# A change to a kernel

A Trainium2 kernel in Tile for eight cores. Each change is traced through the code before it is run; then its result is given, and at the end why.

## The inputs

From the reference program:

~~~python
kernel_name = 'mk_rec_standalone_d1_rec_9f20fc'
def setup_float32(seed: int = 0):
    np.random.seed(seed)
    _w = jnp.asarray
    def _rec_inputs():
        import jax
        import jax.numpy as jnp
        _rk = jax.random.key(0)
        r_sparse_embedding = -9.29491e-06 + 0.100016 * jax.random.normal(jax.random.fold_in(_rk, 1), (1024, 39, 64), jnp.float32)
        return r_sparse_embedding
    r_sparse_embedding = _rec_inputs()
    def _L0_rec_setup():
        import jax, jax.numpy as jnp
        import numpy as np
        B, F, E = (2048, 39, 64)
        HID = [64, 64, 64]
        def _cin_layer(Xk, X0, W, b):
            O = W.shape[0]
            Hk, Fdim = (Xk.shape[1], X0.shape[1])
            Wr = W.reshape(O, Hk, Fdim)
            return jnp.einsum('bhe,bfe,ohf->boe', Xk, X0, Wr) + b[None, :, None]
        key = jax.random.key(0)
        ks = jax.random.split(key, 10)
        x = jax.random.normal(ks[0], (B, F, E), dtype=jnp.float32) * 0.1
        in0, in12 = (F * F, F * HID[0])
        W0 = jax.random.normal(ks[1], (HID[0], in0), dtype=jnp.float32) * 0.02
        b0 = jnp.zeros((HID[0],), dtype=jnp.float32)
        W1 = jax.random.normal(ks[2], (HID[1], in12), dtype=jnp.float32) * 0.02
        b1 = jnp.zeros((HID[1],), dtype=jnp.float32)
        W2 = jax.random.normal(ks[3], (HID[2], in12), dtype=jnp.float32) * 0.02
        b2 = jnp.zeros((HID[2],), dtype=jnp.float32)
        fc_w = jax.random.normal(ks[4], (1, sum(HID)), dtype=jnp.float32) * 0.05
        fc_b = jnp.zeros((1,), dtype=jnp.float32)
        return {'sparse_embedding': x, 'W0': W0, 'b0': b0, 'W1': W1, 'b1': b1, 'W2': W2, 'b2': b2, 'fc_w': fc_w, 'fc_b': fc_b}
    _L0_rec_all = _L0_rec_setup()
    _L0_rec_in = {k: v for k, v in _L0_rec_all.items() if k in ('W0', 'b0', 'W1', 'b1', 'W2', 'b2', 'fc_w', 'fc_b', )}
    del _L0_rec_all
    return {
        "r_sparse_embedding": r_sparse_embedding,
        "L0_rec_W0": _L0_rec_in["W0"],
        "L0_rec_b0": _L0_rec_in["b0"],
        "L0_rec_W1": _L0_rec_in["W1"],
        "L0_rec_b1": _L0_rec_in["b1"],
        "L0_rec_W2": _L0_rec_in["W2"],
        "L0_rec_b2": _L0_rec_in["b2"],
        "L0_rec_fc_w": _L0_rec_in["fc_w"],
        "L0_rec_fc_b": _L0_rec_in["fc_b"],
    }
def setup_inputs():
    return {k: jnp.asarray(v).astype(jnp.bfloat16) for k, v in setup_float32(0).items()}
~~~

## The kernel

This version passes the check below.

~~~python
import concourse.bass as bass
from concourse import mybir
from concourse.masks import make_identity
BF = mybir.dt.bfloat16
F32 = mybir.dt.float32
MUL = mybir.AluOpType.mult
ADD = mybir.AluOpType.add
AF = mybir.ActivationFunctionType
AX = mybir.AxisListType
F, E, H = 39, 64, 64
NB = 128
N = NB * E
CH = [1024, 1024, 2048, 2048, 2048]
C0 = [sum(CH[:i]) for i in range(len(CH))]
SUB = [(c, o, min(1024, w)) for c, w in enumerate(CH) for o in range(0, w, 1024)]
NS = len(SUB)
SH = [(0, 0, 0), (22, 28, 34), (7, 16, 25), (3, 18, 33)]
PAIRS = [(0, 1), (1, 2), (0, 2), (0, 3), (1, 3), (2, 3)]
ONES = float.fromhex("0x1.007f00p+0")
R3 = 3 * F
XR = 78
def pack_runs(i, k):
    pos = []
    for j in range(3):
        d, a = (SH[k][j] - SH[i][j]) % F, SH[i][j]
        if d > 19:
            d, a = F - d, SH[k][j]
        pos.append((d, a))
    (d0, a0), (d1, a1), (d2, a2) = pos
    if d1 - d0 == d2 - d1 and a1 - a0 == a2 - a1:
        return [(0, 3, d0, a0, d1 - d0, a1 - a0)]
    if (d1 - d0) * 77 + a1 - a0 >= 0:
        return [(0, 2, d0, a0, d1 - d0, a1 - a0), (2, 1, d2, a2, 0, 0)]
    return [(0, 1, d0, a0, 0, 0), (1, 2, d1, a1, d2 - d1, a2 - a1)]
def input_shard_spec():
    return {"r_sparse_embedding": (("core_a", "core_b", "hbm"), None, None)}
def kernel(tc, ins, outs):
    nc = tc.nc
    x = ins["r_sparse_embedding"]
    W0, W1, W2 = ins["L0_rec_W0"], ins["L0_rec_W1"], ins["L0_rec_W2"]
    b0, b1, b2 = ins["L0_rec_b0"], ins["L0_rec_b1"], ins["L0_rec_b2"]
    fcw_d, fcb_d = ins["L0_rec_fc_w"], ins["L0_rec_fc_b"]
    out = outs[0]
    xv = x.rearrange("b f e -> f b e")
    xds = [nc.dram_tensor(f"xd{c}", [XR, w], BF) for c, w in enumerate(CH)]
    def xrows(c, dims, first):
        w = CH[c]
        return bass.AP(tensor=xds[c][:].tensor, offset=first * w, ap=[[s * w, n] for s, n in dims] + [[1, w]])
    with (
        tc.sbuf_pool(name="const", bufs=1) as cp,
        tc.sbuf_pool(name="res", bufs=1) as rp,
        tc.sbuf_pool(name="work", bufs=3) as wp,
        tc.sbuf_pool(name="prods", bufs=4) as qp_,
        tc.psum_pool(name="ps", bufs=7) as pp,
        tc.psum_pool(name="pf", bufs=1) as pf,
        tc.manual_schedule(),
    ):
        V, G, A, SP = nc.vector, nc.gpsimd, nc.scalar, nc.sync
        T = [rp.tile([128, 4, w], BF, name=f"T{c}") for c, w in enumerate(CH)]
        Y = rp.tile([115, N // 2], BF, name="Y")
        PQ = cp.tile([NB, 12, E], BF, name="PQ")
        pd = nc.dram_tensor("pd", [12, N], BF)
        def ones(eng, ap):
            eng.memset(ap.bitcast(F32), ONES)
        def xcols(c):
            return xv[:, C0[c] // E : (C0[c] + CH[c]) // E, :]
        def x_xd(c):
            for r in (0, F):
                SP.dma_start(out=xds[c][r : r + F, :].rearrange("f (b e) -> f b e", e=E), in_=xcols(c))
        def x_T(c):
            SP.dma_start(out=T[c][0:F, 0, :].rearrange("f (b e) -> f b e", e=E), in_=xcols(c))
        def T_xd(c, lo=0, hi=2048):
            src = T[c][0:F, 0, lo:hi]
            w, n = CH[c], hi - lo
            SP.dma_start(
                out=bass.AP(tensor=xds[c][:].tensor, offset=lo, ap=[[w, F], [F * w, 2], [1, n]]),
                in_=bass.AP(tensor=src.tensor, offset=src.offset, ap=[[src.ap[0][0], F], [0, 2], [1, n]]),
            )
        def xd_T(c, i, lo, hi):
            w = CH[c]
            def src(dims, first):
                return bass.AP(
                    tensor=xds[c][:].tensor, offset=first * w + lo, ap=[[k * w, n] for k, n in dims] + [[1, hi - lo]]
                )
            if i == 4:
                SP.dma_start(out=T[c][R3:128, 0:3, lo:hi], in_=src([(1, 11), (13, 3)], 0))
            elif i == 0 and c > 1:
                SP.dma_start(out=T[c][F:R3, 0, lo:hi], in_=src([(0, 2), (1, F)], 0))
            else:
                q = SH[i]
                SP.dma_start(out=T[c][0:R3, i, lo:hi], in_=src([(q[1] - q[0], 3), (1, F)], q[0]))
        def x_PQ(h):
            b = slice(64 * h, 64 * h + 64)
            SP.dma_start(
                out=PQ[b, 0:6, :].rearrange("b (i k) e -> b i (k e)", k=2),
                in_=bass.AP(
                    tensor=x[:, :, :].tensor, offset=(64 * h * F + 11) * E, ap=[[F * E, 64], [13 * E, 3], [1, 2 * E]]
                ),
            )
        def prod_pq(h):
            s = slice(64 * h, 64 * h + 64)
            for lo, hi, b in ((0, 4, 2), (4, 6, 0)):
                G.tensor_tensor(PQ[s, 6 + lo : 6 + hi, :], PQ[s, lo:hi, :], PQ[s, b : b + hi - lo, :], MUL)
        def PQ_pd(k, n=1):
            SP.dma_start(
                out=pd[:, 2048 * k : 2048 * (k + n)].rearrange("r (b e) -> b r e", e=E), in_=PQ[32 * k : 32 * (k + n)]
            )
        def pd_Y(k, n=1, eng=SP):
            for p in range(2):
                src = pd[:, 2048 * k : 2048 * (k + n)].rearrange("r (k p n) -> p r k n", p=2, n=1024)[p]
                r = 64 * p + F
                eng.dma_start(
                    out=Y[r : r + 12, 1024 * k : 1024 * (k + n)].rearrange("r (k n) -> r k n", n=1024), in_=src
                )
        w0f = cp.tile([H, F * F], BF, name="w0f")
        w2f = cp.tile([128, H * F // 2], BF, name="w2f")
        w1f = cp.tile([H, H * F], BF, name="w1f")
        fcw = cp.tile([128, 3], BF, name="fcw")
        bv = cp.tile([128, 3], BF, name="bv")
        fcb = cp.tile([1, 1], BF, name="fcb")
        warm_in = cp.tile([128, 512], BF, name="warm_in")
        V.memset(warm_in[:], 0.0)
        warm_ps = pp.tile([128, 512], F32, name="warm_ps", tag="a")
        def spin(n, cols=512):
            for _ in range(n):
                nc.tensor.matmul(warm_ps[:, 0:cols], lhsT=warm_in[:, 0:128], rhs=warm_in[:, 0:cols], start=True, stop=True)
        spin(9)
        x_xd(0)
        SP.dma_start(out=w0f[:], in_=W0[:, :])
        SP.dma_start(
            out=w2f[:], in_=bass.AP(tensor=W2[:, :].tensor, offset=0, ap=[[H * F // 2, 2], [H * F, H], [1, H * F // 2]])
        )
        SP.dma_start(out=w1f[:], in_=W1[:, :])
        for h in range(2):
            G.dma_start(
                out=fcw[H * h : H * h + H, :], in_=fcw_d[:, :].rearrange("a (l o) -> o (a l)", o=H),
                allow_slow_non_contiguous=True,
            )
        G.dma_start(out=bv[:, 0:1], in_=bass.AP(tensor=b0[:].tensor, offset=0, ap=[[0, 2], [1, H], [1, 1]]))
        G.dma_start(out=bv[0:H, 1:2], in_=b1[:].unsqueeze(1))
        G.dma_start(out=bv[0:H, 2:3], in_=b2[:].unsqueeze(1))
        G.dma_start(out=fcb[:], in_=fcb_d[:].unsqueeze(1))
        warm = cp.tile([1, 2], F32, name="warm")
        V.memset(warm[:], 1.0)
        A.activation(warm[0:1, 0:1], warm[0:1, 1:2], AF.Square)
        ident = cp.tile([128, 128], BF, name="ident")
        PWq = cp.tile([H, 7, 128], BF, name="PWq")
        PWr = cp.tile([H, 7, 128], BF, name="PWr")
        Z = cp.tile([128, 95], BF, name="Z")
        V.memset(Z[:], 0.0)
        V.memset(PWq[:, 3:7, :], 0.0)
        V.memset(PWr[:, 6, :], 0.0)
        ones(V, T[0][96:128, 3, :])
        sel = cp.tile([128, 2], BF, name="sel")
        V.memset(sel[:], 0.0)
        V.memset(sel[0:64, 0:1], 1.0)
        V.memset(sel[64:128, 1:2], 1.0)
        self_ = cp.tile([128, 2], F32, name="self_")
        V.tensor_copy(self_[:], sel[:])
        VV = cp.tile([H, R3], BF, name="VV")
        V.memset(VV[:], 0.0)
        make_identity(nc, ident[:])
        ones(V, T[1][96:128, 3, :])
        rest = [T[c][96:128, 3, o : o + 1024] for c in range(2, len(CH)) for o in range(0, CH[c], 1024)]
        for a in rest[:3]:
            ones(G, a)
        xd_T(0, 0, 0, 1024)
        xd_T(0, 4, 0, 1024)
        xd_T(0, 1, 0, 1024)
        xd_T(0, 2, 0, 1024)
        x_xd(1)
        x_T(2)
        xd_T(0, 3, 0, 1024)
        x_PQ(0)
        xd_T(1, 0, 0, 1024)
        xd_T(1, 4, 0, 1024)
        T_xd(2, 0, 1024)
        xd_T(1, 1, 0, 1024)
        xd_T(1, 2, 0, 1024)
        T_xd(2, 1024, 2048)
        xd_T(1, 3, 0, 1024)
        xd_T(2, 0, 0, 1024)
        xd_T(2, 4, 0, 1024)
        xd_T(2, 1, 0, 1024)
        xd_T(2, 2, 0, 1024)
        w1t = cp.tile([H, F, H], BF, name="w1t")
        w1v = w1f[:].rearrange("h (k f) -> h f k", f=F)
        G.tensor_copy(w1t[:, 24:39, :], w1v[:, 24:39, :])
        def make_D(S, D, cpy):
            st, pitch, o0 = S[:].tensor, S[:].ap[0][0], S[:].offset
            V.tensor_tensor(
                D[:, :, 0:39],
                bass.AP(tensor=st, offset=o0 + 1, ap=[[pitch, H], [1, 19], [60, 39]]),
                bass.AP(tensor=st, offset=o0 + 59, ap=[[pitch, H], [59, 19], [60, 39]]),
                ADD,
            )
            cpy(D[:, :, 39:77], D[:, :, 0:38])
        def pack(S, D, PW, lin, engs):
            st, pitch, o0 = S[:].tensor, S[:].ap[0][0], S[:].offset
            dt, dp, d0 = D[:].tensor, D[:].ap[0][0], D[:].offset
            cps = []
            for t, (i, k) in enumerate(PAIRS):
                for j, n, d, a, sd, sa in pack_runs(i, k):
                    cps.append(
                        (
                            PW[:, t, F * j : F * (j + n)].rearrange("h (j f) -> h j f", f=F),
                            bass.AP(
                                tensor=dt, offset=d0 + (d - 1) * 77 + a, ap=[[dp, H], [sd * 77 + sa, n], [1, F]]
                            ),
                        )
                    )
            c13 = d0 + 12 * 77
            cps.append((PW[:, 0:3, R3:128], bass.AP(tensor=dt, offset=c13, ap=[[dp, H], [13, 3], [1, 11]])))
            wt, wp_, w6 = PW[:].tensor, PW[:].ap[0][0], PW[:].offset + 6 * 128
            def twice(col, step, dims, src, first, sdims):
                return (
                    bass.AP(tensor=wt, offset=w6 + col, ap=[[wp_, H], [step, 2]] + dims),
                    bass.AP(tensor=src.tensor, offset=src.offset + first, ap=[src.ap[0], [0, 2]] + sdims),
                )
            cps.append(twice(45, 64, [[2, 3], [1, 2]], D[:], 12 * 77 + 11, [[13, 3], [1, 2]]))
            cps.append(twice(0, 64, [[1, F]], S[:], 0, [[60, F]]))
            if lin:
                ln = o0 + 58
                cps.append((PW[:, 3:6, R3:128], bass.AP(tensor=st, offset=ln, ap=[[pitch, H], [13 * 59, 3], [59, 11]])))
                cps.append(twice(39, 64, [[2, 3], [1, 2]], S[:], 58 + 11 * 59, [[13 * 59, 3], [59, 2]]))
            for n, (o, i) in enumerate(cps):
                e = engs[n % len(engs)]
                (e.copy if e is A else e.tensor_copy)(o, i)
        def transpose_w(PW, L, name, cpy):
            ps = pw[name]
            for t in range(7):
                nc.tensor.transpose(ps[:, t, :], PW[:, t, :], ident[0:H, 0:H])
            cpy(L[:], ps[:])
        pw = {}
        Lq = cp.tile([128, 7, H], BF, name="Lq")
        Lr = cp.tile([128, 7, H], BF, name="Lr")
        Dq = cp.tile([H, 19, 77], BF, name="Dq")
        Dr = cp.tile([H, 19, 77], BF, name="Dr")
        Sq = cp.tile([H, 58, 59], BF, name="Sq")
        Sr = cp.tile([H, 58, 59], BF, name="Sr")
        w0v = w0f[:].rearrange("o (f g) -> o f g", g=F)
        V.tensor_copy(Z[0:H, 31:32], fcw[0:H, 2:3])
        V.tensor_copy(Z[H:128, 63:64], fcw[H:128, 2:3])
        Vx = cp.tile([H, 59], BF, name="Vx")
        V.tensor_copy(Vx[:, 58:59], fcw[0:H, 1:2])
        bias = cp.tile([128, 2], F32, name="bias")
        V.tensor_copy(bias[:, 1:2], fcw[:, 0:1])
        A.copy(Sq[:, 0:39, 39:58], w0v[:, :, 0:19])
        V.tensor_copy(Sq[:, 0:39, 0:39], w0v)
        V.tensor_copy(bias[:, 0:1], bv[:, 0:1])
        V.tensor_copy(Sq[:, 39:58, 0:39], Sq[:, 0:19, 0:39])
        make_D(Sq, Dq, V.tensor_copy)
        pack(Sq, Dq, PWq, False, [V])
        vp = pp.tile([H, F], F32, name="vp", tag="a")
        for h in range(H // 2):
            nc.tensor.matmul(
                vp[:], lhsT=Z[:, 31 - h : 95 - h], rhs=w2f[:, F * h : F * h + F], start=h == 0, stop=h == H // 2 - 1
            )
        A.copy(Vx[:, 0:39], vp[:])
        A.copy(Vx[:, 39:58], vp[:, 0:19])
        A.copy(w1t[:, 8:24, :], w1v[:, 8:24, :])
        P, ps, sb = {}, {}, {}
        fy = pf.tile([128, 64 + NB], F32, name="fy")
        fin, yp = fy[:, 0:64], fy[0:1, 64 : 64 + NB]
        cvec = cp.tile([R3, 1], BF, name="cvec")
        kst = cp.tile([1, 1], F32, name="kst")
        khl = cp.tile([1, 2, 128], BF, name="khl")
        one64 = cp.tile([1, 64], BF, name="one64")
        V.memset(khl[:], 0.0)
        V.memset(one64[:], 1.0)
        nc.tensor.matmul(fin, lhsT=warm_in[:, 0:128], rhs=warm_in[:, 0:64], start=True, stop=False)
        def order(s):
            return (0, 1, 2, 3, 4, 5) if s in (1, 2, 3, 5) else (1, 2, 0, 3, 4, 5)
        def vec(s, ts=None):
            ts = ts or order(s)
            c, o, w = SUB[s]
            if s not in P:
                P[s] = qp_.tile([128, 6, 1024], BF, name="P")
            for n in ts:
                i, k = PAIRS[n]
                e = G if n == {0: 0, 1: 5, 6: 5}.get(s) else V
                cuts = [(e, 0, w)]
                if s in (2, 3, 4, 5) and n == 5:
                    cuts = [(G, 0, w // 2), (V, w // 2, w)]
                for e, a, z in cuts:
                    e.tensor_tensor(P[s][:, n, a:z], T[c][:, i, o + a : o + z], T[c][:, k, o + a : o + z], MUL)
        def squares(s):
            c, o, w = SUB[s]
            r = 64 * (s % 2)
            A.activation(Y[r : r + F, s // 2 * 1024 : s // 2 * 1024 + w], T[c][0:F, 0, o : o + w], AF.Square)
        started = set()
        def bank(nm, s):
            if (nm, s) not in ps:
                ps[nm, s] = pp.tile([128, 512], F32, name="m" + nm, tag="a")
            return ps[nm, s]
        def mm(s, nm, ts=None, last=False):
            c, o, w = SUB[s]
            hw = w // 2
            L = Lq if nm == "q" else Lr
            p = bank(nm, s)
            for n in ts or order(s):
                st = (nm, s) not in started
                started.add((nm, s))
                for hf in range(2):
                    nc.tensor.matmul(
                        p[64 * hf : 64 * hf + 64, 0:hw], lhsT=L[:, n, :], rhs=P[s][:, n, hf * hw : hf * hw + hw],
                        start=st, stop=last and n == 5,
                    )
        def mm2(s, last=False):
            for n in order(s):
                mm(s, "q", [n], last)
                mm(s, "r", [n], last)
        def half_passes(k, rparts=None):
            for nm, L in (("q", Lq), ("r", Lr)):
                for s in (2 * k, 2 * k + 1):
                    hw, st = 512, ("q", s) not in started if nm == "q" else ("r", s) not in started
                    started.add((nm, s))
                    rows = slice(64 * (s % 2), 64 * (s % 2) + 51)
                    parts = rparts if rparts and s % 2 and nm == "r" else [(bank(nm, s), 0, hw)]
                    for p, a, n in parts:
                        for hf in range(2):
                            y = 1024 * k + hf * hw + a
                            nc.tensor.matmul(
                                p[64 * hf : 64 * hf + 64, 0:n], lhsT=L[rows, 6, :], rhs=Y[rows, y : y + n],
                                start=st, stop=not st,
                            )
        def linear(s):
            c, o, w = SUB[s]
            for k in range(w // 128):
                b = (C0[c] + o) // 128 + k
                a = o + 128 * k
                nc.tensor.matmul(fin[:, b : b + 1], lhsT=T[c][0:R3, 0, a : a + 128], rhs=cvec[:], start=False, stop=False)
        def evac(s, nm):
            hw = SUB[s][2] // 2
            sb[nm, s] = wp.tile([128, 512], BF, name="s" + nm)
            k = 0 if nm == "q" else 1
            A.activation(sb[nm, s][:, 0:hw], ps[nm, s][:, 0:hw], AF.Identity, bias=bias[:, k : k + 1])
        def prod(s, eng):
            hw = SUB[s][2] // 2
            sb["p", s] = qp_.tile([128, 512], BF, name="pr")
            eng.tensor_tensor(sb["p", s][:, 0:hw], sb["q", s][:, 0:hw], sb["r", s][:, 0:hw], MUL)
        def finish(s, p=None, ks=None, m=128):
            c, o, w = SUB[s]
            p = p or sb["p", s]
            for k in ks or range(w // 256):
                b = (C0[c] + o) // 128 + k
                for r in range(0, 128, m):
                    nc.tensor.matmul(
                        fin[r : r + m, b : b + w // 256 + 1 : w // 256],
                        lhsT=p[:, 128 * k + r : 128 * k + r + m], rhs=sel[:], start=False, stop=False,
                    )
        def qmm(g):
            n = min(8, F - 8 * g)
            qp = pp.tile([H, 8, 59], F32, name=f"qp{g}", tag="a")
            for i in range(n):
                nc.tensor.matmul(qp[:, i, :], lhsT=w1t[:, 8 * g + i, :] if g else w1v[:, i, :], rhs=Vx[:], start=True, stop=True)
            (V.tensor_copy if g == 2 else A.copy)(Sr[:, 8 * g : 8 * g + n, :], qp[:, 0:n, :])
        for nm in "qr":
            pw[nm] = pp.tile([128, 7, H], BF, name="pw" + nm, tag="a")
        cb = pp.tile([R3, 2], F32, name="cb", tag="a")
        qmm(0)
        qmm(1)
        G.tensor_copy(Sr[:, 39:55, 0:39], Sr[:, 0:16, 0:39])
        qmm(2)
        G.tensor_copy(Sr[:, 55:58, 0:39], Sr[:, 16:19, 0:39])
        G.tensor_copy(
            bass.AP(tensor=VV[:].tensor, offset=VV[:].offset, ap=[VV[:].ap[0], [78, 2], [1, F]]),
            bass.AP(tensor=Vx[:].tensor, offset=Vx[:].offset, ap=[Vx[:].ap[0], [0, 2], [1, F]]),
        )
        qmm(3)
        qmm(4)
        transpose_w(PWq, Lq, "q", A.copy)
        squares(0)
        vec(0, [0, 1])
        make_D(Sr, Dr, V.tensor_copy)
        for a in rest[3:]:
            ones(G, a)
        pack(Sr, Dr, PWr, True, [V, A])
        vec(0, [2, 3, 4, 5])
        spin(2)
        mm(0, "q", [1])
        spin(3)
        transpose_w(PWr, Lr, "r", A.copy)
        mm(0, "q", [0, 2])
        mm(0, "r", [1, 0, 2])
        for n in (3, 4, 5):
            mm(0, "q", [n])
            mm(0, "r", [n])
        squares(1)
        fcbf = cp.tile([1, 1], F32, name="fcbf")
        G.tensor_copy(fcbf[:], fcb[:])
        prod_pq(0)
        vec(1)
        PQ_pd(0, 2)
        pd_Y(0, 2, eng=G)
        xd_T(2, 3, 0, 1024)
        x_T(3)
        xd_T(2, 4, 1024, 2048)
        xd_T(2, 0, 1024, 2048)
        xd_T(2, 1, 1024, 2048)
        xd_T(2, 2, 1024, 2048)
        T_xd(3, 0, 1024)
        xd_T(2, 3, 1024, 2048)
        x_T(4)
        T_xd(3, 1024, 2048)
        x_PQ(1)
        xd_T(3, 4, 0, 1024)
        mm2(1)
        nc.tensor.matmul(cb[:, 0:1], lhsT=VV[:], rhs=bv[0:H, 1:2], start=True, stop=True)
        nc.tensor.matmul(cb[0:1, 1:2], lhsT=bv[0:H, 1:2], rhs=fcw[0:H, 1:2], start=True, stop=False)
        nc.tensor.matmul(cb[0:1, 1:2], lhsT=bv[0:H, 2:3], rhs=fcw[0:H, 2:3], start=False, stop=True)
        A.copy(cvec[:], cb[:, 0:1])
        vec(2)
        V.tensor_tensor(cvec[64:R3, :], cb[64:R3, 0:1], cvec[64:R3, :], mybir.AluOpType.subtract)
        A.activation(kst[:], cb[0:1, 1:2], AF.Identity, bias=fcbf[0:1, 0:1], scale=float(E))
        V.tensor_copy(khl[:, 0, 0:128:64], kst[:].to_broadcast([1, 2]))
        V.tensor_tensor(khl[:, 1, 0:128:64], kst[:].to_broadcast([1, 2]), khl[:, 0, 0:128:64], mybir.AluOpType.subtract)
        squares(2)
        vec(3)
        squares(3)
        prod_pq(1)
        xd_T(3, 1, 0, 1024)
        for i in (2, 0):
            xd_T(3, i, 0, 1024)
        T_xd(4, 0, 1024)
        xd_T(3, 3, 0, 1024)
        xd_T(3, 4, 1024, 2048)
        for i in (0, 1, 2):
            xd_T(3, i, 1024, 2048)
        PQ_pd(2, 2)
        xd_T(3, 3, 1024, 2048)
        T_xd(4, 1024, 2048)
        xd_T(4, 4, 0, 1024)
        xd_T(4, 1, 0, 1024)
        pd_Y(2, 2)
        xd_T(4, 2, 0, 1024)
        xd_T(4, 0, 0, 1024)
        xd_T(4, 3, 0, 1024)
        xd_T(4, 4, 1024, 2048)
        for i in (1, 2, 0, 3):
            xd_T(4, i, 1024, 2048)
        mm2(2)
        for i in range(2):
            nc.tensor.matmul(fin, lhsT=khl[:, i, :], rhs=one64[:], start=False, stop=False)
        linear(0)
        linear(1)
        half_passes(0)
        mm(3, "q", [0, 1, 2])
        mm(3, "r", [0, 1, 2])
        for n in (3, 4, 5):
            mm(3, "q", [n])
            mm(3, "r", [n])
        for s in (0, 1):
            evac(s, "q")
            evac(s, "r")
        prod(0, G)
        vec(4)
        half_passes(1)
        linear(2)
        linear(3)
        squares(4)
        for s in (2, 3):
            evac(s, "q")
            evac(s, "r")
        prod(1, G)
        prod(2, G)
        vec(5)
        squares(5)
        prod(3, G)
        mm2(4)
        vec(6)
        squares(6)
        mm2(5)
        half_passes(2)
        linear(4)
        linear(5)
        for k in range(4):
            finish(k)
        for s in (4, 5):
            evac(s, "q")
            evac(s, "r")
        squares(7)
        vec(7)
        prod(4, G)
        prod(5, G)
        mm2(6)
        s = 7
        parts = [(0, 256), (256, 128), (384, 64), (448, 64)]
        bank("q", s)
        rs = [pp.tile([128, 512], F32, name="mr", tag="a") for _ in parts]
        half_passes(3, [(rs[h], a, n) for h, (a, n) in enumerate(parts)])
        linear(6)
        linear(7)
        finish(4)
        evac(6, "q")
        evac(6, "r")
        prod(6, G)
        c, o, w = SUB[s]
        def mm_part(h):
            a, n_ = parts[h]
            for n in order(s):
                for hf in range(2):
                    nc.tensor.matmul(
                        rs[h][64 * hf : 64 * hf + 64, 0:n_], lhsT=Lr[:, n, :],
                        rhs=P[s][:, n, hf * 512 + a : hf * 512 + a + n_], start=False, stop=n == 5,
                    )
        b0_ = (C0[c] + o) // E
        pr = cp.tile([128, 512], BF, name="pr7")
        mm(7, "q", last=True)
        evac(7, "q")
        fs2 = cp.tile([128, 4, 2], BF, name="fs2")
        def pr_part(h, acc=None):
            a, n = parts[h]
            V.scalar_tensor_tensor(
                pr[:, a : a + n], rs[h][:, 0:n], bias[:, 1:2], sb["q", s][:, a : a + n], ADD, MUL, accum_out=acc
            )
        acc = cp.tile([128, 2], BF, name="acc")
        finish(5, m=64)
        mm_part(0)
        pr_part(0)
        mm_part(1)
        pr_part(1)
        mm_part(2)
        pr_part(2, acc[:, 0:1])
        mm_part(3)
        pr_part(3, acc[:, 1:2])
        finish(6, m=64)
        nc.tensor.matmul(fin, lhsT=warm_in[:, 0:128], rhs=warm_in[:, 0:64], start=False, stop=True)
        fs = cp.tile([128, 64], BF, name="fs")
        A.copy(fs[:], fin)
        f2 = bank("q", 8)
        for k in range(3):
            for m in (0, 64):
                nc.tensor.matmul(
                    f2[m : m + 64, 2 * k : 2 * k + 2], lhsT=pr[:, 128 * k + m : 128 * k + m + 64], rhs=sel[:], start=True, stop=True
                )
        A.copy(fs2[:, 0:3, :], f2[:, 0:6].rearrange("p (k h) -> p k h", h=2))
        for m in range(2):
            nc.tensor.matmul(yp[:, m:NB:2], lhsT=sel[:, m : m + 1], rhs=fs[:], start=m == 0, stop=False)
        for m in range(2):
            nc.tensor.matmul(
                yp[:, b0_ : b0_ + 16].rearrange("o (h k m) -> o k h m", h=2, m=2)[:, 0:3, :, m],
                lhsT=sel[:, m : m + 1], rhs=fs2[:, 0:3, :], start=False, stop=False,
            )
        for h in range(2):
            nc.tensor.matmul(
                yp[:, b0_ + 8 * h + 6 : b0_ + 8 * h + 8], lhsT=sel[:, h : h + 1], rhs=acc[:], start=False, stop=h == 1
            )
        mine = cp.tile([1, NB], BF, name="mine")
        A.copy(mine[:], yp)
        every = cp.tile([1, 8, NB], BF, name="every")
        with tc.collective(replica_groups=[list(range(8))], shared_outs=[every[:]], sems=1) as cc:
            (recv,) = cc.sems
            cc.remote_dma_broadcast_einops(every[:], mine[:], remote_sem=recv, repeat="R p f -> S p R f")
            cc.wait_inc(recv, 16, acquire=[every[:]])
        SP.dma_start(out=out[:, :].rearrange("(r b) o -> o r b", r=8), in_=every[:])
~~~

## The check

Each version is built for the chip and then run in the instruction-level simulator with its race detector on. The run must end, and the outputs must be finite and agree with the reference within bounds. A version can fail by a data race, a semaphore race, a deadlock, NaN or inf, wrong values, a read of memory that it has not written, or a refusal by the build. The simulator fills memory that was never written with NaN and refuses most reads of bytes that still belong to an earlier tile. Tile gives a tile its slot at its first write; tiles of one tag take their slots in the order in which the code first writes them, while other ready work may be reordered; a deadlock over slots is found when the kernel is built. The race detector takes semaphore waits and drains, with what follows from them, as order. Queue order serves between TensorE's matmuls and transposes, except in the row-tile case below; on another engine it does not order a compute instruction's write after an earlier compute instruction's read, whatever the distance. It also counts as data races, when nothing orders them, two engines on one PSUM bank and 32-partition quadrant, reads included; two matmuls from different row tiles of one tiling mode into one bank and quadrant; and two Pool instructions in which different Q7 cores both read or both write the same 16 partitions, the cores being counted from each operand's start partition. A wait on an engine's compute instruction covers its earlier compute instructions. Most reads of SBUF or PSUM bytes last written under another tensor's name are refused, padding included.

## Change 1, to the kernel above

~~~diff
--- before.py
+++ after.py
@@ -270,7 +270,7 @@
         V.memset(one64[:], 1.0)
         nc.tensor.matmul(fin, lhsT=warm_in[:, 0:128], rhs=warm_in[:, 0:64], start=True, stop=False)
         def order(s):
-            return (0, 1, 2, 3, 4, 5) if s in (1, 2, 3, 5) else (1, 2, 0, 3, 4, 5)
+            return (0, 1, 2, 3, 4, 5) if s in (1, 2, 3, 4, 5) else (1, 2, 0, 3, 4, 5)
         def vec(s, ts=None):
             ts = ts or order(s)
             c, o, w = SUB[s]
@@ -379,11 +379,15 @@
         vec(0, [2, 3, 4, 5])
         spin(2)
         mm(0, "q", [1])
-        spin(3)
+        spin(2)
+        nc.tensor.matmul(cb[:, 0:1], lhsT=VV[:], rhs=bv[0:H, 1:2], start=True, stop=True)
+        nc.tensor.matmul(cb[0:1, 1:2], lhsT=bv[0:H, 1:2], rhs=fcw[0:H, 1:2], start=True, stop=False)
+        nc.tensor.matmul(cb[0:1, 1:2], lhsT=bv[0:H, 2:3], rhs=fcw[0:H, 2:3], start=False, stop=True)
+        spin(1, 384)
         transpose_w(PWr, Lr, "r", A.copy)
-        mm(0, "q", [0, 2])
-        mm(0, "r", [1, 0, 2])
-        for n in (3, 4, 5):
+        mm(0, "q", [0, 2, 3])
+        mm(0, "r", [1, 0, 2, 3])
+        for n in (4, 5):
             mm(0, "q", [n])
             mm(0, "r", [n])
         squares(1)
@@ -403,12 +407,8 @@
         xd_T(2, 3, 1024, 2048)
         x_T(4)
         T_xd(3, 1024, 2048)
-        x_PQ(1)
         xd_T(3, 4, 0, 1024)
         mm2(1)
-        nc.tensor.matmul(cb[:, 0:1], lhsT=VV[:], rhs=bv[0:H, 1:2], start=True, stop=True)
-        nc.tensor.matmul(cb[0:1, 1:2], lhsT=bv[0:H, 1:2], rhs=fcw[0:H, 1:2], start=True, stop=False)
-        nc.tensor.matmul(cb[0:1, 1:2], lhsT=bv[0:H, 2:3], rhs=fcw[0:H, 2:3], start=False, stop=True)
         A.copy(cvec[:], cb[:, 0:1])
         vec(2)
         V.tensor_tensor(cvec[64:R3, :], cb[64:R3, 0:1], cvec[64:R3, :], mybir.AluOpType.subtract)
@@ -418,22 +418,23 @@
         squares(2)
         vec(3)
         squares(3)
+        xd_T(3, 1, 0, 1024)
+        for i in (0, 2):
+            xd_T(3, i, 0, 1024)
+        x_PQ(1)
         prod_pq(1)
-        xd_T(3, 1, 0, 1024)
-        for i in (2, 0):
-            xd_T(3, i, 0, 1024)
         T_xd(4, 0, 1024)
         xd_T(3, 3, 0, 1024)
         xd_T(3, 4, 1024, 2048)
         for i in (0, 1, 2):
             xd_T(3, i, 1024, 2048)
+        xd_T(3, 3, 1024, 2048)
         PQ_pd(2, 2)
-        xd_T(3, 3, 1024, 2048)
         T_xd(4, 1024, 2048)
         xd_T(4, 4, 0, 1024)
         xd_T(4, 1, 0, 1024)
+        xd_T(4, 2, 0, 1024)
         pd_Y(2, 2)
-        xd_T(4, 2, 0, 1024)
         xd_T(4, 0, 0, 1024)
         xd_T(4, 3, 0, 1024)
         xd_T(4, 4, 1024, 2048)
@@ -471,11 +472,11 @@
         vec(6)
         squares(6)
         mm2(5)
-        half_passes(2)
         linear(4)
         linear(5)
         for k in range(4):
             finish(k)
+        half_passes(2)
         for s in (4, 5):
             evac(s, "q")
             evac(s, "r")
~~~

### Trace

1. The hunks, in order.
 - Hunk 1: `order(4)` becomes (0,1,2,3,4,5). It touches `vec(4)` and `mm2(4)`: P[4], banks mq4 and mr4.
 - Hunk 2: `spin(3)` becomes `spin(2)`, three `cb` matmuls, then `spin(1, 384)`. The `cb` tile, tag "a", is now first written before `pw["r"]`. Pair 3 of `mm(0, ...)` joins the earlier lists.
 - Hunk 3: `x_PQ(1)` and the old `cb` matmuls leave their places.
 - Hunk 4: the SP queue changes order: `xd_T(3, ...)` first, then `x_PQ(1)`, with `PQ_pd(2, 2)` and `pd_Y(2, 2)` each one place later. `prod_pq(1)` comes after `x_PQ(1)`.
 - Hunk 5: `half_passes(2)` goes after `linear(4)`, `linear(5)` and `finish(0..3)`.

2. Hunk 1: does any pair lose its start or stop? `mm` takes `st` from the `started` set, so the first pair issued, now 0, has start=True for both `hf`. hf 0 writes partitions 0–63 and hf 1 writes 64–127. The page on PSUM says that a start clears the bits of the bank on the written quadrants only, so both halves are reset once each. `mm2(4)` passes no `last`; the stop comes from `half_passes(2)`. All six products of P[4] are still written by `vec(4)`, since `order` is a permutation. The `n == 5` cut for s = 4 does not depend on position. Closed.

3. Hunk 2, operands of `cb`. Who writes `VV` before the matmul? `V.memset(VV[:], 0.0)` covers all 117 columns, then `G.tensor_copy` fills columns 0–38 and 78–116 from `Vx`, just before `qmm(3)`. That is earlier in the text than the new site. `bv[0:H, 1:2]`, `bv[0:H, 2:3]` and both `fcw` halves are loaded by G DMAs near the top. `bv` rows 64–127 of columns 1 and 2 are not loaded, but the matmuls take 0:H only. So every operand has its writer first, and Tile puts a wait on each writer.

4. Do the three matmuls keep their result side by side? The first writes `cb[:, 0:1]`, 117 partitions, start=True. The second writes `cb[0:1, 1:2]` with start=True and clears bits, not data, of quadrant 0, so column 0 survives. The third, start=False, adds at column 1, whose bit the second has set. All three contract over partitions 0–63, hence one row tile. The order among them is unchanged and nothing comes between.

5. Slots of tag "a" (7). First writes now run: warm_ps, vp, qp0, qp1, qp2, qp3, qp4 (seven), pwq, mq0, cb, pwr, mr0, mq1, mr1, mq2, mr2, mq3, mr3. Could `cb` find no slot while warm_ps is held?
 - pwq needs one freed slot: vp ends with `A.copy(Vx[:, 39:58], vp[:, 0:19])`, ahead of the qmm copies.
 - mq0 and cb follow; qp0, qp1, qp3 and qp4 are released by `A.copy` and qp2 by V, none of which waits on a `cb` matmul. At the `cb` write only warm_ps, pwq, mq0 and cb can be live: at most four.
 - warm_ps ends at `spin(1, 384)`; it is already live, so that spin needs no new slot.
 - pwr and mr0: pwr ends with its copy to `Lr`. Then mq0, mr0, cb, mq1, mr1 are five.

6. Does `cb`, now held longer, block later tiles? Through mr2 the held ones are mq0, mr0, mq1, mr1, mq2, mr2 and cb: exactly seven. mq3 needs one back. The readers of `cb` are `A.copy(cvec[:], cb[:, 0:1])`, `V.tensor_tensor(cvec[64:R3, :], ...)` after `vec(2)`, and the `kst` activation. `vec(2)` needs P[2], the third of four P slots, and T[2] from DMA; nothing there waits on mq3. mr3 is the eighth, and needs `evac(0, "q")`, whose inputs are `half_passes(0)`, issued on TensorE before `mm(3, ...)`. ACT reaches that evacuation after `squares(3)`, which needs T[2] only. No cycle appears.

7. Bank sharing by the readers of `cb`: `cvec` orders the V read after the ACT copy. The `kst` activation reads partition 0, quadrant 0; the V read is at 64–116, quadrants 2 and 3. The page on PSUM confines collisions to one bank and quadrant. The writes to `cb` now finish even earlier relative to these. Clean.

8. The `mm(0)` split: q gets 1, then 0, 2, 3, then 4, 5; r gets 1, 0, 2, 3, then 4, 5. Each pair occurs once per bank. `Lr` comes from `transpose_w(PWr, ...)` before the first r matmul. All P[0] products were traced by `vec(0, [0, 1])` and `vec(0, [2, 3, 4, 5])` above. `spin(1, 384)` writes columns 0–383 of a 512-wide tile and nothing reads it. No harm found.

9. Hunks 3 and 4: does `prod_pq(1)` read before the load? `x_PQ(1)` writes `PQ[64:128, 0:6]` and stands directly ahead of `prod_pq(1)`, which reads those bytes and writes columns 6–11. `PQ_pd(2, 2)` follows, reading partitions 64–127, then `pd_Y(2, 2)` reads columns 4096–8191 of `pd` and writes Y columns 2048–4095. The chain stays in text order, so each has its wait. On Pool the neighbours are the same: the half of `vec(3)` before and `prod(0, G)` after; both use other tiles, and `prod_pq(0)` is on partitions 0–63.

10. Can SP and Pool hold each other? SP waits at `PQ_pd(2, 2)` for `prod_pq(1)`; Pool waits there for `x_PQ(1)`, earlier on SP. Ahead of it SP has `xd_T(3, ...)`, which need `T_xd(3, ...)` (already issued) and, for plane 3, the ones from G, issued in `rest` long before. The Pool half of `vec(3)` needs T[2] loads, which are earlier on SP too. Swapping planes 0 and 2 writes disjoint planes: plane 0 gets partitions 39–116, plane 2 gets 0–116. It closes without a cycle.

11. Hunk 5: `finish(3)` needs `prod(3, G)`, which needs `evac(3, ...)`, which needs `half_passes(1)`, all ahead. Before `prod(3, G)` Pool does its half of `vec(5)`, needing P[5]; that takes P[1]'s slot, released by `mm2(1)`. Nothing waits on `half_passes(2)`, which now follows. Evacuations of 4 and 5 still come after it in the text, so they read complete banks. Its Y rows are 0–50 and 64–114: 39 from `squares`, 12 from `pd_Y(2, 2)`, all written earlier in the text.

12. Accumulation and row tiles at the new site: `started` holds ("q",4), ("r",4), ("q",5), ("r",5), so start is False and stop True. Even s uses rows from 0, odd s rows from 64, each in its own bank, so no two row tiles of that mode meet in one. `finish` and `linear` write `fin` in the other pool, with start=False after the early start=True. The additions commute up to rounding.

13. Forecast: no fault was met. The riskiest new access is the early `cb` write among the seven slots; it closes because its readers, the last being `A.activation(kst[:], cb[0:1, 1:2], ...)`, wait for no tile that needs its slot. The version is expected to pass, with a small remainder for slot timing in the builder.

Verdict before the run: it passes the check (chance of passing: 94 in 100).

### Result

The version passed the check.

## Why change 1 passed

A near version read memory that it had not written, or went out of bounds:

~~~text
concourse.bass_interp.WorkerFailure: Worker process crashed during simulation: 1 (exit code 1), 2 (exit code 1), 3 (exit code 1), 4 (exit code 1), 5 (exit code 1), 6 (exit code 1), 7 (exit code 1), 8 (exit code 1)
Worker 1 raised RuntimeError: Attempt to read data for sbuf tensor PQ_120 (id: 12) accessed memory that's uninitialized
(The other workers' errors are in this exception's `raised`, and on stderr.)
~~~

From that version to this one:

~~~diff
--- before.py
+++ after.py
@@ -419,9 +419,9 @@
         vec(3)
         squares(3)
-        prod_pq(1)
         xd_T(3, 1, 0, 1024)
         for i in (0, 2):
             xd_T(3, i, 0, 1024)
         x_PQ(1)
+        prod_pq(1)
         T_xd(4, 0, 1024)
         xd_T(3, 3, 0, 1024)
~~~

The likeliest place to break was the move of `x_PQ(1)`. The change takes it out from ahead of `xd_T(3, 4, 0, 1024)` and puts it after the first-half `xd_T(3, ...)` loads of planes 1, 0 and 2, beside `prod_pq(1)`. `x_PQ(1)` is the only writer of `PQ[64:128, 0:6]`, and `prod_pq(1)` reads exactly those bytes.

The version holds because `x_PQ(1)` stands directly ahead of `prod_pq(1)` in the text. The Pool multiplies therefore have a write to depend on, and Tile waits for the load.

The near version differs only in having `prod_pq(1)` after `squares(3)`, ahead of the loads. No earlier line writes partitions 64–127 of `PQ`, since `x_PQ(0)` fills 0–63. Its run stopped on `PQ_120`, "accessed memory that's uninitialized". The message names the tensor, not the instruction; the order leaves `prod_pq(1)` as the only reader of `PQ` ahead of its write.

The check and the message show that such a read of unwritten bytes is refused: it needs an earlier write in the traced order, and Tile makes no dependency on a write traced later. In the kernel before the change, the earlier place of `x_PQ(1)` gave the same protection.

The later chain, `PQ_pd(2, 2)`, `pd_Y(2, 2)`, `half_passes(2)`, also keeps text order. The near order on a chip: not run.

The trace in hindsight. The forecast was right. Step 9 decided it: `x_PQ(1)` "stands directly ahead of `prod_pq(1)`, which reads those bytes", the very order that the near version lacks.

Step 11 is false in "Nothing waits on `half_passes(2)`": `evac(4, ...)` and `evac(5, ...)` read the banks it completes, as that step's own later sentence implies. What holds is that `finish(0..3)` do not need it.

Recounted and correct: 51 rows per half of `Y`, at most four tag "a" slots at the `cb` write, seven through mr2. The pass settles the doubt over slot timing in step 13. No step rested on left-out lines.

To carry over. When a load and its consumer are both moved to retime a queue, check that the load still precedes the consumer in the text for the exact partitions read, because Tile builds the wait only from a write already traced.
